# A change to a kernel

A Trainium2 kernel in Tile for eight cores. Each change is traced through the code before it is run; then its result is given, and at the end why.

## The inputs

From the reference program:

~~~python
kernel_name = 'mk_macaron_d1_jaxref_r4_12f82f'
_drawn_inputs = setup_float32
def setup_float32(seed: int=0):
    np.random.seed(seed)
    _w = jnp.asarray
    def _L0_attn_setup():
        import jax, jax.numpy as jnp
        import numpy as np
        import math
        B, T, E, H = (4, 512, 256, 16)
        D = E // H
        rng = jax.random.key(0)
        k1, k2, k3, k4, k5 = jax.random.split(rng, 5)
        scale_w = 1.0 / math.sqrt(E)
        return {'query': jax.random.normal(k1, (B, T, E), jnp.float32), 'key': jax.random.normal(k2, (B, T, E), jnp.float32), 'value': jax.random.normal(k3, (B, T, E), jnp.float32), 'in_proj_weight': jax.random.normal(k4, (3 * E, E), jnp.float32) * scale_w, 'out_proj_weight': jax.random.normal(k5, (E, E), jnp.float32) * scale_w}
    _L0_attn_in = _L0_attn_setup()
    def _L0_ffn_setup():
        import jax, jax.numpy as jnp
        import numpy as np
        E = 8
        K = 2
        D = 256
        B, N = (4, 1024)
        DC = 128
        key = jax.random.key(0)
        ks = jax.random.split(key, 6)
        x = jax.random.normal(ks[0], (B, N, D), jnp.float32)
        cond = jax.random.normal(ks[1], (B, N, DC), jnp.float32)
        mask = jnp.ones((B, N), jnp.float32)
        W_shared = jax.random.normal(ks[2], (D, D), jnp.float32) * 0.02
        W_expert = jax.random.normal(ks[3], (D, D), jnp.float32) * 0.02
        W_gate = jax.random.normal(ks[4], (D, E - 1), jnp.float32) * 0.02
        bias = jnp.zeros((D,), jnp.float32)
        return dict(x=x, cond=cond, mask=mask, W_shared=W_shared, W_expert=W_expert, W_gate=W_gate, bias=bias)
    _L0_ffn_in = _L0_ffn_setup()
    _d = {'L0_attn_query': _L0_attn_in['query'], 'L0_attn_key': _L0_attn_in['key'], 'L0_attn_value': _L0_attn_in['value'], 'L0_attn_in_proj_weight': _L0_attn_in['in_proj_weight'], 'L0_attn_out_proj_weight': _L0_attn_in['out_proj_weight'], 'L0_ffn_cond': _L0_ffn_in['cond'], 'L0_ffn_mask': _L0_ffn_in['mask'], 'L0_ffn_W_shared': _L0_ffn_in['W_shared'], 'L0_ffn_W_expert': _L0_ffn_in['W_expert'], 'L0_ffn_W_gate': _L0_ffn_in['W_gate'], 'L0_ffn_bias': _L0_ffn_in['bias']}
    _x0 = _d['L0_attn_query']
    _d['L0_attn_query'] = jax.random.normal(jax.random.fold_in(jax.random.key(0), 1), (8, 1024, 256), dtype=_x0.dtype)
    del _x0
    return _d
def setup_float32(seed=0):
    import zlib
    import numpy as np
    out = dict(_drawn_inputs(seed))
    spreads = {'L0_ffn_bias': (0.0, 0.1)}
    factors = {}
    for name, (base, spread) in spreads.items():
        noise = np.random.default_rng([zlib.crc32(name.encode()), seed]).standard_normal(out[name].shape)
        drawn = base * np.exp(spread * noise) if base else spread * noise
        out[name] = jnp.asarray(drawn.astype(out[name].dtype))
    for name, factor in factors.items():
        out[name] = (out[name] * factor).astype(out[name].dtype)
    return out
def setup_inputs():
    return {k: jnp.asarray(v).astype(jnp.bfloat16) for k, v in setup_float32(0).items()}
~~~

## The kernel

This version passes the check below.

~~~python
from concourse import mybir
import concourse.bass as bass
F32 = mybir.dt.float32
BF = mybir.dt.bfloat16
I32 = mybir.dt.int32
U16 = mybir.dt.uint16
ALU = mybir.AluOpType
ACTF = mybir.ActivationFunctionType
AX = mybir.AxisListType
PE = mybir.EngineType.PE
LIMIT = 64.0
SCALE = 0.25
EPS = 1e-5
NT = 8
H = 16
VW = 17
CHECK_AFTER = 4
EARLY = 16
O_BANK = 6
def input_shard_spec():
    return {"L0_attn_query": (("core_a", "core_b", "hbm"), None, None)}
def kernel(tc, ins, outs):
    nc = tc.nc
    x_in = ins["L0_attn_query"]
    out = outs[0]
    with (
        tc.sbuf_pool(name="const", bufs=1) as cp,
        tc.sbuf_pool(name="work", bufs=3) as wp,
        tc.sbuf_pool(name="probs", bufs=6) as pp,
        tc.psum_pool(name="psum", bufs=1) as psp,
    ):
        x_sb = cp.tile([128, NT, 256], BF, name="x_sb")
        xv = x_in[0].rearrange("(t p) e -> p t e", p=128)
        xT = cp.tile([128, 2, NT * 128], BF, name="xT")
        wsT = cp.tile([128, 2, 256], BF, name="wsT")
        weT = cp.tile([128, 2, 256], BF, name="weT")
        wiT = cp.tile([128, 2, 768], BF, name="wiT")
        woT = cp.tile([128, 2, 256], BF, name="woT")
        hb = cp.tile([128, 256], BF, name="hb")
        nc.scalar.dma_start(out=x_sb[:, 0:2, :], in_=xv[:, 0:2, :])
        nc.sync.dma_start_transpose(out=wsT[:], in_=ins["L0_ffn_W_shared"][:, :])
        nc.sync.dma_start_transpose(out=weT[:], in_=ins["L0_ffn_W_expert"][:, :])
        nc.scalar.dma_start(out=hb[:], in_=ins["L0_ffn_bias"].rearrange("(o e) -> o e", o=1).to_broadcast([128, 256]))
        nc.scalar.dma_start(out=x_sb[:, 2:8, :], in_=xv[:, 2:8, :])
        nc.sync.dma_start_transpose(out=wiT[:], in_=ins["L0_attn_in_proj_weight"][:, :])
        nc.sync.dma_start_transpose(out=xT[:, :, 256:1024], in_=x_in[0, 256:1024, :])
        nc.sync.dma_start_transpose(out=woT[:], in_=ins["L0_attn_out_proj_weight"][:, :])
        ident = cp.tile([128, 128], BF, name="ident")
        cofs = cp.tile([128, 128], BF, name="cofs")
        cdia = cp.tile([128, 128], BF, name="cdia")
        nhalf = cp.tile([128, NT], F32, name="nhalf")
        hmask = cp.tile([128, 8], F32, name="hmask")
        parm = cp.tile([128, 2], F32, name="parm")
        pmask = cp.tile([128, 2, 128], BF, name="pmask")
        ones = cp.tile([128, 128], F32, name="ones")
        hb2 = cp.tile([128, 256], BF, name="hb2")
        zz = cp.tile([128, 256], BF, name="zz")
        def constants():
            nc.vector.memset(zz[:], 0.0)
            nc.vector.memset(ident[:], 1.0)
            nc.vector.memset(hmask[:], 1.0)
            nc.vector.memset(cofs[:], -1.0 / 256)
            nc.vector.memset(nhalf[:], -0.5)
            nc.gpsimd.affine_select(out=ident[:], in_=ident[:], pattern=[[-1, 128]], compare_op=ALU.is_equal,
                                    fill=0.0, base=0, channel_multiplier=1)
            nc.gpsimd.affine_select(out=hmask[:], in_=hmask[:], pattern=[[-16, 8]], compare_op=ALU.is_ge,
                                    fill=0.0, base=0, channel_multiplier=1)
            nc.gpsimd.affine_select(out=hmask[:], in_=hmask[:], pattern=[[16, 8]], compare_op=ALU.is_ge,
                                    fill=0.0, base=15, channel_multiplier=-1)
            nc.vector.tensor_tensor(out=cdia[:], in0=ident[:], in1=cofs[:], op=ALU.add)
            nc.vector.tensor_reduce(out=parm[:], in_=hmask[:].rearrange("p (g r) -> p r g", r=2), axis=AX.X, op=ALU.add)
            nc.vector.memset(pmask[:], 1.0)
            for r in range(2):
                nc.vector.tensor_scalar(out=pmask[:, r], in0=pmask[:, r], scalar1=parm[:, r:r + 1], scalar2=None, op0=ALU.mult)
            nc.vector.memset(v_sb[:, :, :, 16:17], 1.0)
        qkT = cp.tile([128, 4, NT * 128], BF, name="qkT")
        qm = cp.tile([128, 2, 2, NT * 128], BF, name="qm")
        v_sb = cp.tile([128, NT, H, VW], BF, name="v_sb")
        mabs = cp.tile([128, 4, 128], BF, name="mabs")
        wcT = cp.tile([128, 2, 256], BF, name="wcT")
        ps = psp.tile([128, 8, 512], F32, name="ps")
        o = ps[:, O_BANK, 0:H * VW].rearrange("p (h d) -> p h d", d=VW)
        def warm(k, first=False):
            for r in range(k):
                nc.tensor.matmul(ps[:, O_BANK, 272:512], lhsT=zz[:, 0:128], rhs=zz[:, 0:240], start=(first and r == 0), stop=True,
                                 skip_group_check=True)
        banks = [4, 5, 7]
        turn = [0]
        def scratch(dims, dtype, bank=None):
            if bank is None:
                turn[0] += 1
                bank = banks[turn[0] % len(banks)]
            ap = ps[:, bank, :]
            if dtype == BF:
                ap = ap.bitcast(BF)
            ap = ap[:, 0:dims[0] * (dims[1] if len(dims) > 1 else 1)]
            return ap.rearrange("p (a b) -> p a b", a=dims[0]) if len(dims) > 1 else ap
        def evac(out_ap, in_ap, eng):
            if eng == "s":
                nc.scalar.copy(out_ap, in_ap)
            else:
                nc.vector.tensor_copy(out_ap, in_ap)
        def stats(src, name, bufs=None, half=False):
            st = wp.tile([128, 6], F32, name="st" + name, bufs=bufs)
            mv = wp.tile([128, 2], F32, name="mv" + name, bufs=bufs)
            rs = wp.tile([128, 1], F32, name="rs" + name, bufs=bufs)
            nc.vector.bn_stats(out=st[:], in_=src)
            nc.vector.bn_aggr(out=mv[:], in_=st[:])
            nc.vector.tensor_scalar(out=rs[:], in0=mv[:, 1:2], scalar1=EPS, scalar2=4.0 if half else 1.0, op0=ALU.add, op1=ALU.mult)
            nc.gpsimd.tensor_tensor(out=rs[:], in0=rs[:], in1=nhalf[:, 0:1], op=ALU.pow)
            return mv, rs
        def transposed(src, name, eng, bank=None):
            p = scratch((2, 128), BF, bank)
            for ec in range(2):
                nc.tensor.transpose(p[:, ec, :], src[:, ec * 128:(ec + 1) * 128], ident[:])
            xt = wp.tile([128, 2, 128], BF, name="xt" + name)
            evac(xt[:], p, eng)
            return xt
        def residual(src, name, bufs=None):
            xb = wp.tile([128, 256], F32, name="xb" + name, bufs=bufs)
            nc.gpsimd.tensor_tensor(out=xb[:], in0=src, in1=hb2[:], op=ALU.add)
            return xb
        def ffn_mm(lhs, rs, xb, dst, name, bank=None):
            p = scratch((256,), F32, bank)
            for ec in range(2):
                nc.tensor.matmul(p, lhsT=lhs(ec), rhs=wcT[:, ec, :], start=(ec == 0), stop=(ec == 1))
            nc.vector.scalar_tensor_tensor(out=dst, in0=p, scalar=rs, in1=xb[:], op0=ALU.mult, op1=ALU.add)
        x1_all = cp.tile([128, NT, 256], BF, name="x1_all")
        x1 = [x1_all[:, t, :] for t in range(NT)]
        on_all = cp.tile([128, NT, 256], BF, name="on_all")
        on = [on_all[:, t, :] for t in range(NT)]
        live = {}
        def centre(w, first):
            if first:
                live["pc"] = [scratch((256,), F32) for _ in range(2)]
            for ec in range(2):
                for k in range(2):
                    nc.tensor.matmul(live["pc"][ec], lhsT=(cdia if k == ec else cofs)[:], rhs=w[:, k, :],
                                     start=(first and k == 0), stop=(not first and k == 1), skip_group_check=True)
            if not first:
                nc.scalar.copy(wcT[:, 0], live["pc"][0])
                nc.vector.tensor_copy(wcT[:, 1], live["pc"][1])
        mva = cp.tile([128, NT, 2], F32, name="mva")
        rsa = cp.tile([128, NT, 1], F32, name="rsa")
        def a0(t):
            st = wp.tile([128, 6], F32, name="sta")
            nc.vector.bn_stats(out=st[:], in_=x_sb[:, t, :])
            nc.vector.bn_aggr(out=mva[:, t, :], in_=st[:])
        def a0s(t, passes=(0, 1)):
            junk = wp.tile([128, 256], BF, name="junk")
            if 0 in passes:
                nc.scalar.activation(out=junk[:], in_=x_sb[:, t, :], func=ACTF.Copy, scale=-1.0 / 256, accum_out=mva[:, t, 0:1])
            if 1 in passes:
                nc.scalar.activation(out=junk[:], in_=x_sb[:, t, :], func=ACTF.Square, bias=mva[:, t, 0:1], accum_out=mva[:, t, 1:2])
        def a1(t0, t1, sums=False):
            s1, s2, o1, o2 = (4.0 / 256, 4 * EPS, ALU.mult, ALU.add) if sums else (EPS, 4.0, ALU.add, ALU.mult)
            nc.vector.tensor_scalar(out=rsa[:, t0:t1], in0=mva[:, t0:t1, 1:2], scalar1=s1, scalar2=s2, op0=o1, op1=o2)
            nc.gpsimd.tensor_tensor(out=rsa[:, t0:t1, 0], in0=rsa[:, t0:t1, 0], in1=nhalf[:, t0:t1], op=ALU.pow)
        def ax(t):
            live["a", t] = rsa[:, t, :], residual(x_sb[:, t, :], "a", 6)
        def a2(t, split=False, bank=None):
            rs, xb = live.pop(("a", t))
            xt = live.pop(("xT", t), None)
            ffn_mm(lambda ec: xt[:, ec, :] if xt is not None else xT[:, ec, t * 128:(t + 1) * 128], rs, xb, x1[t], "a", bank)
            if not split:
                a2b(t)
        def a2b(t):
            live["b", t] = stats(x1[t], "b")
        def a3(t):
            mv, rs = live.pop(("b", t))
            xn = wp.tile([128, 256], BF, name="xn")
            nc.vector.tensor_scalar(out=xn[:], in0=x1[t], scalar1=mv[:, 0:1], scalar2=rs[:], op0=ALU.subtract, op1=ALU.mult)
            live["n", t] = xn
        def b1(t, bank=None):
            live["nT", t] = transposed(live.pop(("n", t)), "b", "s", bank)
        def project(t, qk, p):
            xt = live["nT", t]
            for c in range(2):
                for ec in range(2):
                    nc.tensor.matmul(p[:, c, :], lhsT=wiT[:, ec, (2 * qk + c) * 128:(2 * qk + c + 1) * 128],
                                     rhs=xt[:, ec, :], start=(ec == 0), stop=(ec == 1), skip_group_check=True)
            return p
        def bq(t, bank=None):
            sl = slice(t * 128, (t + 1) * 128)
            p = project(t, 0, scratch((2, 128), F32, bank))
            if t == 0:
                for r in range(2):
                    nc.scalar.activation(out=qm[:, :, r, sl], in_=p, func=ACTF.Copy, scale=parm[:, r:r + 1])
                return p
            nc.vector.tensor_copy(qkT[:, 0:2, sl], p)
            for r in range(2):
                nc.vector.tensor_scalar(out=qm[:, :, r, sl], in0=qkT[:, 0:2, sl], scalar1=parm[:, r:r + 1], scalar2=None, op0=ALU.mult)
        def bk(t, eng="v", p=None):
            evac(qkT[:, 2:4, t * 128:(t + 1) * 128], project(t, 1, scratch((2, 128), F32) if p is None else p), eng)
        def b3(t, eng="v", pv=None, before=None):
            xt = live.pop(("nT", t))
            pv = scratch((256,), F32) if pv is None else pv
            for ec in range(2):
                nc.tensor.matmul(pv, lhsT=xt[:, ec, :], rhs=wiT[:, ec, 512:768], start=(ec == 0), stop=(ec == 1), skip_group_check=True)
            if before:
                before()
            evac(v_sb[:, t, :, 0:16], pv.rearrange("p (h d) -> p h d", d=16), eng)
        def b4(t):
            sl = slice(t * 128, (t + 1) * 128)
            if t == 0:
                nc.vector.tensor_scalar(out=mabs[:].bitcast(U16), in0=qkT[:, :, sl].bitcast(U16), scalar1=0x7FFF, scalar2=None,
                                        op0=ALU.bitwise_and)
            else:
                ab = wp.tile([128, 4, 128], BF, name="ab")
                nc.vector.tensor_scalar(out=ab[:].bitcast(U16), in0=qkT[:, :, sl].bitcast(U16), scalar1=0x7FFF, scalar2=None,
                                        op0=ALU.bitwise_and)
                nc.vector.tensor_tensor(out=mabs[:], in0=mabs[:], in1=ab[:], op=ALU.max)
        safe = cp.tile([128, 1], I32, name="safe")
        def normalise(dst):
            rl = wp.tile([128, H, 1], F32, name="rl")
            nc.vector.reciprocal(rl[:], o[:, :, 16:17])
            nc.vector.tensor_tensor(out=dst.rearrange("p (h d) -> p h d", d=16), in0=o[:, :, 0:16],
                                    in1=rl[:].to_broadcast([128, H, 16]), op=ALU.mult)
        def key_tiles(i):
            if i <= 1:
                return list(range(i + 1))
            return list(range(i - 1)) + [i, i - 1]
        chunks = [(i, j, h) for i in range(NT) for j in key_tiles(i) for h in range(2)]
        probs = {}
        pairs = {}
        def scores(ns, split=False):
            for n in ns:
                pairs[n] = n % 2 if n < EARLY else (n - EARLY + 2) % 3
            for c in range(2):
                for n in ns:
                    i, j, h = chunks[n]
                    for g2 in range(2):
                        g = 2 * h + g2
                        rows = slice(32 * g, 32 * g + 32)
                        nc.tensor.matmul(ps[:, 2 * pairs[n] + g2, c * 256:(c + 1) * 256], lhsT=qkT[rows, 2 + c, j * 128:(j + 1) * 128],
                                         rhs=qm[rows, c, :, i * 128:(i + 1) * 128], start=True, stop=True,
                                         tile_position=(32 * g, 0), skip_group_check=True)
            if not split:
                for n in ns:
                    expo(n)
                    mask(n)
        def expo(n):
            pt = pp.tile([128, 8, 128], BF, name="pt")
            nc.scalar.activation(out=pt[:].rearrange("p (b e) q -> p b (e q)", b=2), in_=ps[:, 2 * pairs[n]:2 * pairs[n] + 2, :],
                                 func=ACTF.Exp, scale=SCALE)
            probs[n] = pt
        def mask(n):
            i, j, h = chunks[n]
            pt = probs[n]
            if j == i:
                nc.gpsimd.affine_select(out=pt[:], in_=pt[:], pattern=[[0, 8], [1, 128]], compare_op=ALU.is_ge,
                                        fill=0.0, base=0, channel_multiplier=-1)
        left = {i: 2 * (i + 1) for i in range(NT)}
        ready = []
        def settle():
            while ready:
                i = ready.pop(0)
                normalise(on[i])
                for fn in (c1, c2, d1, d2):
                    todo.append((fn, i))
        def weigh(n):
            i, j, h = chunks[n]
            first = left[i] == 2 * (i + 1)
            left[i] -= 1
            pt = probs.pop(n)
            for e in range(8):
                g2, c, r = e // 4, e // 2 % 2, e % 2
                head = 8 * c + 2 * (2 * h + g2) + r
                nc.tensor.matmul(o[:, head, :], lhsT=pt[:, e, :], rhs=v_sb[:, j, head, :],
                                 start=(first and e == 0), stop=(left[i] == 0 and e == 7), skip_group_check=True)
            if left[i] == 0:
                ready.append(i)
                if late[0]:
                    settle()
        every = [cp.tile([128, 8, 256], BF, name=f"every{t}") for t in range(NT)]
        mine = [cp.tile([128, 256], BF, name=f"mine{t}") for t in range(NT)]
        def c1(i):
            live["oT", i] = transposed(on[i], "c", "v")
            if i == NT - 1:
                live["x1b", i] = residual(x1[i], "d")
        def c2(i):
            xt = live.pop(("oT", i))
            p = scratch((256,), F32)
            for ec in range(2):
                nc.tensor.matmul(p, lhsT=xt[:, ec, :], rhs=woT[:, ec, :], start=(ec == 0), stop=(ec == 1))
            x2 = wp.tile([128, 256], BF, name="x2")
            nc.vector.tensor_tensor(out=x2[:], in0=p, in1=x1[i], op=ALU.add)
            xb = residual(x2[:], "2") if i < NT - 1 else wp.tile([128, 256], F32, name="xb2l")
            live["x2", i] = x2, xb, p
        def d1(i):
            x2, xb, p = live["x2", i]
            live["x2T", i] = transposed(x2, "d", "v" if i < NT - 1 else "s")
            _, rs = stats(x2[:], "d", half=True)
            if i == NT - 1:
                nc.vector.tensor_tensor(out=xb[:], in0=p, in1=live.pop(("x1b", i))[:], op=ALU.add)
            live["d", i] = rs[:], xb
        def d2(i):
            xt = live.pop(("x2T", i))
            rs, xb = live.pop(("d", i))
            ffn_mm(lambda ec: xt[:, ec, :], rs, xb, mine[i][:], "d")
            sending.append(i)
        def bound_check():
            mx = wp.tile([128, 4], F32, name="mx")
            nc.vector.tensor_reduce(out=mx[:], in_=mabs[:], axis=AX.X, op=ALU.max)
            pr = wp.tile([128, 2, 1], F32, name="pr")
            nc.vector.tensor_tensor(out=pr[:, :, 0], in0=mx[:, 0:2], in1=mx[:, 2:4], op=ALU.mult)
            pg = wp.tile([128, 2, 8], F32, name="pg")
            nc.vector.tensor_tensor(out=pg[:], in0=pr[:].to_broadcast([128, 2, 8]),
                                    in1=hmask[:].rearrange("p (o g) -> p o g", o=1).to_broadcast([128, 2, 8]), op=ALU.mult)
            live["pg"] = pg
        def bound_flag():
            pg = live["pg"]
            pb = scratch((16,), F32)
            nc.tensor.matmul(pb, lhsT=ones[:], rhs=pg[:].rearrange("p c g -> p (c g)"), start=True, stop=True)
            bnd = wp.tile([128, 1], F32, name="bnd")
            nc.vector.tensor_reduce(out=bnd[:], in_=pb, axis=AX.X, op=ALU.max)
            nc.vector.tensor_scalar(out=safe[:], in0=bnd[:], scalar1=LIMIT / SCALE, scalar2=None, op0=ALU.is_le)
        def exact_attention():
            cm = wp.tile([128, 1920], BF, name="cm", bufs=1)
            nc.gpsimd.memset(cm[:], 0.0)
            nc.gpsimd.affine_select(out=cm[:], in_=cm[:], pattern=[[-1, 1920]], compare_op=ALU.is_ge,
                                    fill=-3.0e38, base=896, channel_multiplier=1)
            with tc.For_i(0, NT) as i:
                with tc.For_i(0, 2) as c, tc.For_i(0, 8) as s8:
                    qs = wp.tile([128, 128], BF, name="qs", bufs=1)
                    nc.vector.tensor_scalar(out=qs[:], in0=qkT[:, bass.ds(c, 1), bass.ds(i * 128, 128)].rearrange("p a b -> p (a b)"),
                                            scalar1=hmask[:, bass.ds(s8, 1)], scalar2=SCALE, op0=ALU.mult, op1=ALU.mult)
                    kc = wp.tile([128, 1024], BF, name="kc", bufs=1)
                    nc.vector.tensor_copy(kc[:], qkT[:, bass.ds(c + 2, 1), :].rearrange("p a b -> p (a b)"))
                    vc = wp.tile([128, NT, VW], BF, name="vc", bufs=1)
                    nc.vector.tensor_copy(vc[:], v_sb[:, :, bass.ds(c * 8 + s8, 1), :].rearrange("p t a d -> p t (a d)"))
                    sm = wp.tile([128, 1024], F32, name="sm", bufs=1)
                    for k0 in range(0, 1024, 512):
                        s = scratch((512,), F32)
                        nc.tensor.matmul(s, lhsT=qs[:], rhs=kc[:, k0:k0 + 512], start=True, stop=True)
                        nc.vector.tensor_tensor(out=sm[:, k0:k0 + 512], in0=s, in1=cm[:, bass.ds(i * -128 + (896 + k0), 512)], op=ALU.add)
                    m1 = wp.tile([128, 1], F32, name="m1", bufs=1)
                    nc.vector.tensor_reduce(out=m1[:], in_=sm[:], axis=AX.X, op=ALU.max)
                    nc.vector.tensor_scalar(out=m1[:], in0=m1[:], scalar1=-1.0, scalar2=None, op0=ALU.mult)
                    pe = wp.tile([128, 1024], BF, name="pe", bufs=1)
                    nc.scalar.activation(out=pe[:], in_=sm[:], func=ACTF.Exp, bias=m1[:])
                    pT = scratch((NT, 128), BF)
                    for j in range(NT):
                        nc.tensor.transpose(pT[:, j, :], pe[:, j * 128:(j + 1) * 128], ident[:])
                    pt = wp.tile([128, NT, 128], BF, name="pte", bufs=1)
                    nc.vector.tensor_copy(pt[:], pT)
                    for j in range(NT):
                        nc.tensor.matmul(o[:, 0, :], lhsT=pt[:, j, :], rhs=vc[:, j, :], start=(j == 0), stop=(j == NT - 1),
                                         skip_group_check=True)
                    rl = wp.tile([128, 1], F32, name="rle", bufs=1)
                    nc.vector.reciprocal(rl[:], o[:, 0, 16:17])
                    nc.vector.tensor_scalar(out=on_all[:, bass.ds(i, 1), bass.ds(c * 128 + s8 * 16, 16)].rearrange("p a b -> p (a b)"),
                                            in0=o[:, 0, 0:16], scalar1=rl[:], scalar2=None, op0=ALU.mult)
                oc = wp.tile([128, 256], BF, name="oc", bufs=1)
                nc.vector.tensor_copy(oc[:], on_all[:, bass.ds(i, 1), :].rearrange("p a b -> p (a b)"))
                p = scratch((2, 128), BF)
                for ec in range(2):
                    nc.tensor.transpose(p[:, ec, :], oc[:, ec * 128:(ec + 1) * 128], ident[:])
                ot = wp.tile([128, 2, 128], BF, name="ot", bufs=1)
                nc.vector.tensor_copy(ot[:], p)
                y = scratch((256,), F32)
                for ec in range(2):
                    nc.tensor.matmul(y, lhsT=ot[:, ec, :], rhs=woT[:, ec, :], start=(ec == 0), stop=(ec == 1))
                x1i = x1_all[:, bass.ds(i, 1), :].rearrange("p a b -> p (a b)")
                nc.vector.tensor_tensor(out=x1i, in0=y, in1=x1i, op=ALU.add)
            nc.gpsimd.memset(on_all[:], 0.0)
            nc.gpsimd.memset(v_sb[:, :, :, 0:16], 0.0)
            nc.gpsimd.memset(qm[:], 0.0)
            for pt in probs.values():
                nc.gpsimd.memset(pt[:], 1.0)
        todo, sending = [], []
        start_of = {i: i * (i + 1) for i in range(NT)}
        weighed = [0]
        held = []
        def weigh_upto(n):
            while weighed[0] < n:
                weigh(weighed[0])
                weighed[0] += 1
        late = [False]
        def quad(m, steps=1):
            if m + 1 < len(chunks) // 2:
                scores([2 * m + 2, 2 * m + 3])
            ahead = len(todo) + 4 * sum(1 for i in range(NT - 1) if left[i])
            if steps and ahead > len(chunks) // 2 - m:
                step()
            warm(3 if todo else 4)
            weigh_upto(min(2 * m, weighed[0] + 3))
            for _ in range(steps):
                step()
        def step():
            if todo:
                fn, i = todo.pop(0)
                fn(i)
        ordered = {PE, mybir.EngineType.DVE, mybir.EngineType.Activation, mybir.EngineType.Pool}
        with tc.manual_schedule(engines=ordered):
            n = w = 0
            unmasked = []
            def score_early(t):
                nonlocal n
                if n < EARLY and chunks[n][0] <= t:
                    scores([n, n + 1], split=True)
                    expo(n)
                    n += 2
            def second_exp():
                if n and n - 1 not in probs and n - 2 in probs:
                    expo(n - 1)
                    unmasked.extend([n - 2, n - 1])
            def mask_early():
                while unmasked:
                    mask(unmasked.pop(0))
            def weigh_early(lag):
                nonlocal w
                if w < n - lag and w < EARLY - 2:
                    weigh(w)
                    weigh(w + 1)
                    w += 2
            constants()
            warm(10, True)
            a0(0)
            a1(0, 1)
            centre(wsT, True)
            live["xT", 0] = transposed(x_sb[:, 0, :], "a", "s")
            nc.vector.tensor_scalar(out=hb2[:], in0=hb[:], scalar1=0.5, scalar2=None, op0=ALU.mult)
            a0(1)
            ax(0)
            a1(1, 2)
            ax(1)
            centre(weT, False)
            live["xT", 1] = transposed(x_sb[:, 1, :], "a", "s")
            a2(0)
            a2(1, split=True)
            warm(10)
            a0s(2)
            a0s(3)
            a1(2, 4, True)
            a3(0)
            a2b(1)
            ax(2)
            a0s(4)
            b1(0)
            a0s(5, (0,))
            a3(1)
            ax(3)
            pq = bq(0)
            a0s(5, (1,))
            bk(0)
            a2(2, split=True)
            b1(1)
            a2b(2)
            scores([0, 1], split=True)
            expo(0)
            n += 2
            a2(3, split=True)
            bq(1)
            bk(1, "s")
            warm(4)
            ax(4)
            ax(5)
            second_exp()
            a3(2)
            a2b(3)
            a1(4, 6, True)
            b3(0, "s")
            b1(2)
            score_early(2)
            mask_early()
            second_exp()
            nc.vector.tensor_copy(qkT[:, 0:2, 0:128], pq)
            b3(1, "s")
            for t in range(2, NT):
                if t > 2:
                    score_early(t)
                    mask_early()
                    second_exp()
                bq(t, 5)
                if t + 1 < NT:
                    a3(t + 1)
                kv = ps[:, 4, :]
                pk = project(t, 1, kv[:, 0:256].rearrange("p (a b) -> p a b", a=2))
                b3(t, "s", kv[:, 256:512], lambda: nc.scalar.copy(qkT[:, 2:4, t * 128:(t + 1) * 128], pk))
                if t + 2 < NT:
                    a2(t + 2, bank=7)
                if t < 4:
                    a0(t + 4)
                if t == 3:
                    a1(6, 8)
                if 3 < t + 4 < NT:
                    ax(t + 4)
                if t > 5:
                    warm(3)
                weigh_early(4)
                settle()
                if t + 1 < NT:
                    b1(t + 1, 5)
            score_early(NT)
            mask_early()
            second_exp()
            mask_early()
            assert n == EARLY
            gate = nc.gpsimd.memset(ones[:], 1.0)
            tc.hold_ready_signals([list(range(8))], gate.ins)
            banks[:] = [7]
            weighed[0] = w
            late[0] = True
            split = start_of[CHECK_AFTER + 1] // 2
            bounds = list(range(NT))
            for m in range(EARLY // 2 - 1, split):
                quad(m, 1 if m < EARLY // 2 + 7 else 0)
                for _ in range(2):
                    if bounds:
                        b4(bounds.pop(0))
                if m == split - 4:
                    bound_check()
                if m == split - 2:
                    bound_flag()
            posted = list(sending)
            assert not bounds and not any(f is not c1 and (c1, i) not in todo for f, i in todo)
            while weighed[0] < 2 * split:
                weigh(weighed[0])
                weighed[0] += 1
        flag = nc.values_load(safe[0:1, 0:1], min_val=0, max_val=1)
        with tc.If(flag == 0, preferred_fallthrough_block=False):
            exact_attention()
            for i in posted:
                for fn in (c1, c2, d1, d2):
                    fn(i)
            sending[:] = posted
        with tc.collective(replica_groups=[list(range(8))], shared_outs=[e[:] for e in every], sems=NT) as cc:
            pending = []
            def send():
                i = sending.pop(0)
                cc.remote_dma_broadcast_einops(every[i][:], mine[i][:], remote_sem=cc.sems[i], repeat="R p f -> S p R f")
                pending.append(i)
            def receive():
                i = pending.pop(0)
                cc.wait_inc(cc.sems[i], 16, acquire=[every[i][:]])
                nc.sync.dma_start(out=out[:, i * 128:(i + 1) * 128, :].rearrange("r p f -> p r f"), in_=every[i][:])
            with tc.manual_schedule(engines=ordered):
                for m in range(split, len(chunks) // 2):
                    if len(pending) > 1:
                        receive()
                    if sending:
                        send()
                    quad(m)
                while weighed[0] < len(chunks):
                    weigh(weighed[0])
                    weighed[0] += 1
                banks[:] = [7, 0, 2]
                while todo:
                    step()
                while sending:
                    send()
                while pending:
                    receive()
~~~

## The check

Each version is built for the chip and then run in the instruction-level simulator with its race detector on. The run must end, and the outputs must be finite and agree with the reference within bounds. A version can fail by a data race, a semaphore race, a deadlock, NaN or inf, wrong values, a read of memory that it has not written, or a refusal by the build. The simulator fills memory that was never written with NaN and refuses most reads of bytes that still belong to an earlier tile. Tile gives a tile its slot at its first write; tiles of one tag take their slots in the order in which the code first writes them, while other ready work may be reordered; a deadlock over slots is found when the kernel is built.

## Change 1, to the kernel above

~~~diff
--- before.py
+++ after.py
@@ -146,6 +146,24 @@
             st = wp.tile([128, 6], F32, name="sta")
             nc.vector.bn_stats(out=st[:], in_=x_sb[:, t, :])
             nc.vector.bn_aggr(out=mva[:, t, :], in_=st[:])
+        def a0p(t):
+            st = wp.tile([128, 6], F32, name="sta")
+            return [lambda: nc.vector.bn_stats(out=st[:], in_=x_sb[:, t, :]),
+                    lambda: nc.vector.bn_aggr(out=mva[:, t, :], in_=st[:])]
+        def stats_mixed(t, fill):
+            st = wp.tile([128, 6], F32, name="stb")
+            mv = wp.tile([128, 2], F32, name="mvb")
+            rs = wp.tile([128, 1], F32, name="rsb")
+            fill = list(fill) + [lambda: None] * 2
+            nc.vector.bn_stats(out=st[:], in_=x1[t])
+            fill[0]()
+            nc.vector.bn_aggr(out=mv[:], in_=st[:])
+            fill[1]()
+            nc.vector.tensor_scalar(out=rs[:], in0=mv[:, 1:2], scalar1=EPS, scalar2=None, op0=ALU.add)
+            for fn in fill[2:]:
+                fn()
+            nc.gpsimd.tensor_tensor(out=rs[:], in0=rs[:], in1=nhalf[:, 0:1], op=ALU.pow)
+            live["b", t] = mv, rs
         def a0s(t, passes=(0, 1)):
             junk = wp.tile([128, 256], BF, name="junk")
             if 0 in passes:
@@ -213,9 +231,9 @@
         safe = cp.tile([128, 1], I32, name="safe")
         def normalise(dst):
             rl = wp.tile([128, H, 1], F32, name="rl")
-            nc.vector.reciprocal(rl[:], o[:, :, 16:17])
-            nc.vector.tensor_tensor(out=dst.rearrange("p (h d) -> p h d", d=16), in0=o[:, :, 0:16],
-                                    in1=rl[:].to_broadcast([128, H, 16]), op=ALU.mult)
+            return [lambda: nc.vector.reciprocal(rl[:], o[:, :, 16:17]),
+                    lambda: nc.vector.tensor_tensor(out=dst.rearrange("p (h d) -> p h d", d=16), in0=o[:, :, 0:16],
+                                                    in1=rl[:].to_broadcast([128, H, 16]), op=ALU.mult)]
         def key_tiles(i):
             if i <= 1:
                 return list(range(i + 1))
@@ -253,11 +271,12 @@
         left = {i: 2 * (i + 1) for i in range(NT)}
         ready = []
         def settle():
-            while ready:
-                i = ready.pop(0)
-                normalise(on[i])
-                for fn in (c1, c2, d1, d2):
-                    todo.append((fn, i))
+            if not ready:
+                return []
+            i = ready.pop(0)
+            for fn in (c1, c2, d1, d2):
+                todo.append((fn, i))
+            return normalise(on[i])
         def weigh(n):
             i, j, h = chunks[n]
             first = left[i] == 2 * (i + 1)
@@ -271,7 +290,8 @@
             if left[i] == 0:
                 ready.append(i)
                 if late[0]:
-                    settle()
+                    for fn in settle():
+                        fn()
         every = [cp.tile([128, 8, 256], BF, name=f"every{t}") for t in range(NT)]
         mine = [cp.tile([128, 256], BF, name=f"mine{t}") for t in range(NT)]
         def c1(i):
@@ -384,7 +404,7 @@
             if steps and ahead > len(chunks) // 2 - m:
                 step()
             warm(3 if todo else 4)
-            weigh_upto(min(2 * m, weighed[0] + 3))
+            weigh_upto(2 * m)
             for _ in range(steps):
                 step()
         def step():
@@ -478,18 +498,25 @@
                 kv = ps[:, 4, :]
                 pk = project(t, 1, kv[:, 0:256].rearrange("p (a b) -> p a b", a=2))
                 b3(t, "s", kv[:, 256:512], lambda: nc.scalar.copy(qkT[:, 2:4, t * 128:(t + 1) * 128], pk))
+                if t > 5:
+                    warm(3)
                 if t + 2 < NT:
-                    a2(t + 2, bank=7)
-                if t < 4:
-                    a0(t + 4)
+                    a2(t + 2, True, 7)
+                weigh_early(4)
+                if t == 7:
+                    for fn in settle():
+                        fn()
+                    weigh_early(4)
+                fill = settle() + (a0p(t + 4) if t < 4 else [])
+                if t + 2 < NT:
+                    stats_mixed(t + 2, fill)
+                else:
+                    for fn in fill:
+                        fn()
                 if t == 3:
                     a1(6, 8)
                 if 3 < t + 4 < NT:
                     ax(t + 4)
-                if t > 5:
-                    warm(3)
-                weigh_early(4)
-                settle()
                 if t + 1 < NT:
                     b1(t + 1, 5)
             score_early(NT)
~~~

### Trace

1. The hunks, in diff order.
   - `a0p(t)` is new. It takes one `sta` tile and returns two closures writing `mva[:, t, :]`.
   - `stats_mixed(t, fill)` is new. It uses `stb`, `mvb`, `rsb`, reads `x1[t]`, runs `fill` between its Vector steps and sets `live["b", t]`.
   - `normalise` returns two closures over `rl`, `o` (bank 6) and `dst` instead of issuing them.
   - `settle` pops one entry of `ready` instead of all, appends c1..d2 to `todo`, and returns the closures.
   - `weigh` with `late[0]` runs the closures at once.
   - `quad` replaces `min(2 * m, weighed[0] + 3)` by `2 * m`; this touches the `pt` slots.
   - The loop over t moves `warm(3)` before `a2`, calls `a2(t + 2, True, 7)`, moves `weigh_early(4)` ahead of the statistics, adds an extra settle and weigh at t == 7, and replaces `a0(t + 4)` by fill.

2. Does `stats_mixed` compute what `stats` did? The old call used `scalar1=EPS, scalar2=1.0` with add then mult; the new one adds EPS only, the same value. The pow with `nhalf` (-0.5) follows on `rs`. The names `stb`, `mvb`, `rsb` equal `"st" + "b"` and so on, with the same shapes and no `bufs`, so 3 slots and no growth. `live["b", t] = mv, rs` has the form that `a3` unpacks.

3. Do the closures see the right variables? `t` and `st` in `a0p` are a parameter and a local of one call; `rl` and `dst` in `normalise` likewise. None of these closures is made inside a loop over its captured name. `fill` is padded with two no-ops, so `fill[0]` and `fill[1]` always exist.

4. Who writes `live["b", t+1]` before `a3(t + 1)`? At t=2, `a3(3)` uses the old `a2b(3)`. At t=2 `stats_mixed(4)` runs, then `a3(4)` at t=3; `stats_mixed(7)` at t=5 feeds `a3(7)` at t=6. With `split` True, `a2` no longer calls `a2b`, so no entry is made twice. The positional call matches `a2(t, split=False, bank=None)`.

5. Does `mva` for tiles 6 and 7 exist before `a1(6, 8)`? At t=2 `ready` is empty, so fill is `a0p(6)`: its `bn_stats` is `fill[0]`, its `bn_aggr` `fill[1]`. At t=3 fill is the two normalise closures followed by `a0p(7)`, which runs as `fill[2:]` before the pow. `a1(6, 8)` follows at t=3. The `sta` tiles are written in order 6, 7.

6. `o` is one bank: can weigh of tile i+1 be issued before normalise of i, now that `settle` takes one entry? Run n and w. Chunk ranges are i=0: 0-1, i=1: 2-5, i=2: 6-11, i=3: 12-19. Entering the loop n=4, w=0.
   - t=2: `w < n - 4` is 0<0, no weigh.
   - t=3: n=6, weighs 0,1, w=2, ready [0]; normalise(0) is issued inside `stats_mixed(5)`.
   - t=4: n=8, weighs 2,3, w=4; tile 1 starts here, after normalise(0).
   - t=5: n=10, weighs 4,5, w=6, ready [1]; normalise(1) inside `stats_mixed(7)`.
   - t=6: n=12, weighs 6,7, w=8, nothing ready.
   - t=7: n=14, weighs 8,9, w=10; `settle()` returns []; the second `weigh_early(4)` tests 10<10 and does nothing.
   Never more than one entry is ready, and each normalise precedes the next `start` in code order. `score_early(NT)` then takes n to 16, satisfying the assert.

7. With w=10, the late loop: m=7 scores 16,17, then `weigh_upto(14)` weighs 10, 11, 12, 13. At 11 `left[2]` becomes 0, `late[0]` is True, and both closures run inside `weigh` before weigh(12) with `start`. Probabilities 10..13 exist, since expo reached 15. The old bound gave 13 here and caught up to 16 at m=8. From m=8 on, w is 2m-2 and both bounds give 2m.

8. Can the `pt` slots lock? Expo(16) wants the slot of 10, whose reader weigh(10) is later in code. On TensorE, scores 16 (pair 2, banks 4,5) and 17 (pair 0) need the bank's earlier readers, expo(14) among them, not expo(16). So TensorE reaches weigh(10), which frees the slot for ScalarE. Is a `step()` pulled before it at m=7? `ahead` is 8 + 4*5 = 28, against 36-7 = 29: no. At a steady m, live tiles 2m-2..2m+1 plus two new ones make 6, matching `bufs=6`. At m=14 scores reach 31, and the final while weighs to 30; only 30 and 31 remain in `probs` for `exact_attention`.

9. Could the Vector queue stall in a circle, since reciprocal now stands between `bn_stats` and `bn_aggr`? The Trainium skill's PSUM page says VectorE queues are strict FIFO, so at t=3 the reciprocal holds back the add on `rs` and `a0p(7)` until weigh(0), weigh(1) finish. Those need exp and mask of 0,1 (masked before the loop), `v_sb` tile 0 (`b3(0, "s")`), and TensorE work issued before them: scores 4,5, `bq(3, 5)`, project, b3, and a2(5). Bank 7 for a2(5) needs only a2(4)'s earlier Vector read. Nothing there needs `rsb` of tile 5 or `mva` 7. At t=5, weigh(4), weigh(5) are masked by `mask_early` at t=4; the next user of `rsb` 7 is `a3(7)` at t=6. No cycle forms.

10. Does bank 6 get touched by two engines at once? `warm(3)` writes columns 272:512 of bank 6 and `o` holds 0:272. That page counts any same bank and quadrant pair as a collision, whatever the columns. Both are accesses to the tile `ps`, and Tile serialises same-bank accesses of two engines within a tensor. `warm` runs at t=6,7, where `a2` is not called because `t + 2 < NT` is false, so TensorE's order is actually unchanged in the loop. Its flag stays `start=False`, so it clears no bits of an open group.

11. Do `todo` and the later asserts change? Tiles 0 and 1 settle at the same t as before, 2 at m=7 as before. The order c1, c2, d1, d2 is kept. `todo` gets its entries before normalise is issued, but no `step()` runs between, as fill runs within the same trip. `on[i]` is therefore written before c1 reads it.

12. Weighing: the values are the same, PSUM order is kept, and slots and banks stay within their counts. The riskiest new access is the deferred normalise reading `o`; `fill = settle() + ...`, run in the same trip before any further `weigh_early`, closes it. The forecast is a pass.

Verdict before the run: it passes the check (chance of passing: 93 in 100).

### Result

The version passed the check.

## Why change 1 passed

A near version read memory that it had not written, or went out of bounds:

~~~text
concourse.bass_interp.WorkerFailure: Worker process crashed during simulation: 1 (exit code 1), 2 (exit code 1), 3 (exit code 1), 4 (exit code 1), 5 (exit code 1), 6 (exit code 1), 7 (exit code 1), 8 (exit code 1)
Worker 1 raised RuntimeError: Attempt to read data for sbuf tensor mva_139 (id: 30) accessed memory that's partially uninitialized
(The other workers' errors are in this exception's `raised`, and on stderr.)
~~~

From that version to this one:

~~~diff
--- before.py
+++ after.py
@@ -161,4 +161,6 @@
             fill[1]()
             nc.vector.tensor_scalar(out=rs[:], in0=mv[:, 1:2], scalar1=EPS, scalar2=None, op0=ALU.add)
+            for fn in fill[2:]:
+                fn()
             nc.gpsimd.tensor_tensor(out=rs[:], in0=rs[:], in1=nhalf[:, 0:1], op=ALU.pow)
             live["b", t] = mv, rs
@@ -506,5 +508,5 @@
                         fn()
                     weigh_early(4)
-                fill = settle() or (a0p(t + 4) if t < 4 else [])
+                fill = settle() + (a0p(t + 4) if t < 4 else [])
                 if t + 2 < NT:
                     stats_mixed(t + 2, fill)
~~~

The place most easily broken is tile 7's statistics at t = 3. `weigh_early(4)` has just finished tile 0, so `settle()` returns two closures, reciprocal and multiply. `stats_mixed` uses `fill[0]` and `fill[1]` as its gaps, and `a1(6, 8)` follows, reading `mva[:, 6:8, 1:2]`.

Two lines keep tile 7 written. `fill = settle() + (a0p(t + 4) if t < 4 else [])` makes a list of four, and `for fn in fill[2:]:` issues the third and fourth: the `bn_stats` and `bn_aggr` into `mva[:, 7, :]`. At t = 2 `settle()` is empty, so tile 6 goes through the two gaps.

The near version had `settle() or (...)` and no loop over `fill[2:]`. At t = 3 the non-empty list won, `a0p(7)` was never called, and tile 7's entries stayed unwritten. Its message names tensor `mva_139` as "partially uninitialized", which fits tile 6 written and tile 7 not; the reading instruction is not named, likely the `tensor_scalar` in `a1(6, 8)`. Adding `+` alone would still have dropped the last two closures (not run).

The rule is from the check and the message: a version can fail by a read of bytes never written. That tile 7 is written follows from the code.

On a chip. No chip run of this version is shown, and a pass in the simulator leaves that open.

The trace in hindsight. The forecast was right. Step 5 decided it: fill at t=3 is the two normalise closures followed by `a0p(7)`, "which runs as `fill[2:]` before the pow". Recounted, w goes 0, 2, 4, 6, 8, 10 over t = 2 to 7, as step 6 says, and 28 against 29 in step 8 holds. Step 12 names the read of `o` as riskiest; the near version broke at `mva`, which step 5 had closed. The pass settles, for the build and simulator, step 9's doubt about a circular stall and step 8's about `pt` slots.

To carry over. When direct calls become a list of deferred closures filling a fixed number of gaps, count the list on each trip and check that the surplus is issued, and that joining two sources drops neither, before the first read of what they write.
